# A change to a kernel

A Trainium2 kernel in raw Bass. Each change is traced through the code before it is run; then its result is given, and at the end why.

## The inputs

From the reference program:

~~~python
kernel_name = 'mk_adj_resnorm_d1_adj_r2_406f9f'
_drawn_inputs = setup_inputs
def setup_inputs(seed: int=0):
    np.random.seed(seed)
    _w = jnp.asarray
    def _rec_inputs():
        import jax
        import jax.numpy as jnp
        _gk = jax.random.key(seed)
        x = -0.0001538 + 1 * jax.random.normal(jax.random.fold_in(_gk, 1), (32, 256, 384), jnp.float32)
        _a = jax.random.bernoulli(jax.random.fold_in(_gk, 2), 0.0078125, (32, 256, 256))
        _af = _a.astype(jnp.float32)
        _af = _af * jax.random.uniform(jax.random.fold_in(_gk, 3), (32, 256, 256), jnp.float32, 0.05, 0.999992)
        adj = _af
        return (x, adj)
    x, adj = _rec_inputs()
    def _L0_gnn_setup():
        import jax, jax.numpy as jnp
        import numpy as np
        B, N, D, H = (8, 512, 384, 12)
        HD = D // H
        def _split_heads(x):
            b, n, _ = x.shape
            return x.reshape(b, n, H, HD).transpose(0, 2, 1, 3)
        key = jax.random.key(seed)
        ks = jax.random.split(key, 10)
        input_graph = jax.random.normal(ks[0], (B, N, D), dtype=jnp.float32)
        u = jax.random.uniform(ks[1], (B, N, N), dtype=jnp.float32)
        keep = jax.random.uniform(ks[2], (B, N, N)) < 0.15
        adj = jnp.where(keep, u, 0.0)
        s = 1.0 / np.sqrt(D)
        Wq = jax.random.normal(ks[3], (D, D), dtype=jnp.float32) * s
        bq = jnp.zeros((D,), dtype=jnp.float32)
        Wk = jax.random.normal(ks[4], (D, D), dtype=jnp.float32) * s
        bk = jnp.zeros((D,), dtype=jnp.float32)
        Wv = jax.random.normal(ks[5], (D, D), dtype=jnp.float32) * s
        bv = jnp.zeros((D,), dtype=jnp.float32)
        beta = jnp.asarray(0.1, dtype=jnp.float32)
        return {'input_graph': input_graph, 'adj': adj, 'Wq': Wq, 'bq': bq, 'Wk': Wk, 'bk': bk, 'Wv': Wv, 'bv': bv, 'beta': beta}
    _L0_gnn_all = _L0_gnn_setup()
    _L0_gnn_in = {k: v for k, v in _L0_gnn_all.items() if k in ('Wq', 'bq', 'Wk', 'bk', 'Wv', 'bv', 'beta')}
    del _L0_gnn_all
    return {'x': x, 'adj': adj, 'L0_gnn_Wq': _L0_gnn_in['Wq'], 'L0_gnn_bq': _L0_gnn_in['bq'], 'L0_gnn_Wk': _L0_gnn_in['Wk'], 'L0_gnn_bk': _L0_gnn_in['bk'], 'L0_gnn_Wv': _L0_gnn_in['Wv'], 'L0_gnn_bv': _L0_gnn_in['bv'], 'L0_gnn_beta': _L0_gnn_in['beta']}
def setup_inputs(seed=0):
    import zlib
    import numpy as np
    out = dict(_drawn_inputs(seed))
    spreads = {'L0_gnn_bq': (0.0, 0.322), 'L0_gnn_bk': (0.0, 0.8), 'L0_gnn_bv': (0.0, 0.1)}
    factors = {}
    for name, (base, spread) in spreads.items():
        noise = np.random.default_rng([zlib.crc32(name.encode()), seed]).standard_normal(out[name].shape)
        drawn = base * np.exp(spread * noise) if base else spread * noise
        out[name] = jnp.asarray(drawn.astype(out[name].dtype))
    for name, factor in factors.items():
        out[name] = (out[name] * factor).astype(out[name].dtype)
    return out
~~~

## The kernel

This version passes the check below.

~~~python
from contextlib import ExitStack
import concourse.bass as bass
from concourse import mybir
F32 = mybir.dt.float32
F32R = mybir.dt.float32r
I32 = mybir.dt.int32
ALU = mybir.AluOpType
ACT = mybir.ActivationFunctionType
P = 128
MASKED = -9.0e15
BIG = 3.0e38
EPS = 1e-5
RSQRT_SEED = 0x5F3759DF
NEWTON = 3
DMA = 16
def graph_attention_program(nc, x, adj, wq, bq, wk, bk, wv, bv, beta, out):
    B, N, D = x.shape
    HD = 32
    H = D // HD
    T = N // P
    C = D // P
    G = D // P
    J = P // HD
    NH = 4
    NX = 6
    XB = 5
    HV = 8
    NJ = 4
    NP = 8
    CHAIN = 4 * NEWTON + 2
    scale = float(HD) ** -0.5
    def by_blocks(n, h):
        return n < B - 1 and h % 3 != 2
    def jobs_of(n, h):
        if n < B - 1:
            jobs = {
                0: (("O", 1, n - 2),),
                1: (("X", 0, n + 2), ("K", 0, n + 1)),
                2: (("G", 1, n - 2), ("Q", 0, n + 1)),
                3: (("K", 1, n + 1),),
                4: (("O", 2, n - 2),),
                5: (("V", 0, n + 1),),
                6: (("G", 2, n - 2), ("Q", 1, n + 1)),
                7: (("X", 1, n + 2), ("Q", 2, n + 1)),
                8: (("O", 0, n - 1),),
                9: (("X", 2, n + 2), ("K", 2, n + 1)),
                10: (("G", 0, n - 1),),
                11: (("V", 1, n + 1),),
            }
        else:
            jobs = {
                0: (("O", 1, n - 2),),
                1: (("O", 2, n - 2),),
                2: (("G", 1, n - 2),),
                3: (("G", 2, n - 2),),
                5: (("O", 0, n),),
                7: (("G", 0, n),),
                8: (("O", 0, n - 1),),
                9: (("O", 1, n - 1),),
                10: (("G", 0, n - 1), ("G", 1, n - 1)),
                11: (("O", 2, n - 1), ("O", 1, n)),
            }
        turn = () if by_blocks(n, h) else (("T", h, n),)
        return turn + tuple(job for job in jobs.get(h, ()) if 0 <= job[2] < B)
    first_jobs = tuple(("X", c, 0) for c in range(C))
    first_jobs += tuple(("Q", g, 0) for g in range(G)) + (("K", 0, 0),)
    second_jobs = tuple(("K", g, 0) for g in range(1, G))
    second_jobs += tuple(("V", t, 0) for t in range(T)) + tuple(("X", c, 1) for c in range(C))
    last_jobs = (("G", 2, B - 2), ("G", 1, B - 1), ("O", 2, B - 1), ("G", 2, B - 1))
    ring = [*first_jobs, *second_jobs, *(job for n in range(B) for h in range(H) for job in jobs_of(n, h)), *last_jobs]
    place = {job: r for r, job in enumerate(ring)}
    turned_before = [0]
    for step in range(B * H):
        turned_before.append(turned_before[-1] + (not by_blocks(step // H, step % H)))
    heads_slot = {job[1:]: i % 2 for i, job in enumerate([job for job in ring if job[0] == "O"])}
    def on_act(job):
        return job[0] in "QVXO" or (job[0] == "T" and (job[2] < B - 1 or job[1] % 2 == 1))
    def on_dve(job):
        return job[0] in "KXG" or (job[0] == "T" and not on_act(job))
    act_taken, dve_taken = [0], [0]
    for job in ring:
        act_taken.append(act_taken[-1] + on_act(job))
        dve_taken.append(dve_taken[-1] + on_dve(job))
    x_v = x.rearrange("b (t p) d -> b p t d", p=P)
    adj_v = adj.rearrange("b (t p) k -> b p t k", p=P)
    out_v = out.rearrange("b (t p) d -> b p t d", p=P)
    ctx = ExitStack()
    with ctx:
        def sb(name, shape, dt=F32):
            return ctx.enter_context(nc.sbuf_tensor(name, shape, dt))
        def sem(name):
            return ctx.enter_context(nc.semaphore(name))
        blocks = sb("blocks", [P, 2, 2 * J, HV, T, HD])
        w_raw = blocks[:, 1, :, :, :, :].rearrange("p k h t q -> p (k h t q)")[:, 0:3 * C * D].rearrange(
            "p (n c d) -> p n c d", n=3, c=C)
        w_high = sb("w_high", [P, 3, C, D], F32R)
        w_low = sb("w_low", [P, 3, C, D], F32R)
        qk_bias = sb("qk_bias", [P, 2, G])
        bv_row = sb("bv_row", [P, D])
        beta_col = sb("beta_col", [P, 1])
        ident = sb("ident", [P, P])
        x_sb = sb("x_sb", [P, XB, T, D])
        adj_sb = sb("adj_sb", [P, 2, T, N])
        adj_beta = sb("adj_beta", [P, T, N])
        bias_sb = sb("bias_sb", [P, 2, T, N])
        xt_high = sb("xt_high", [P, 2, C, N], F32R)
        xt_low = sb("xt_low", [P, 2, C, N], F32R)
        qk = sb("qk", [P, 2, 2, G, N])
        v_sb = sb("v_sb", [P, 3, T, D])
        neg_scores = sb("neg_scores", [P, T * NH, N])
        neg_max = sb("neg_max", [P, 2, T, H])
        probs = sb("probs", [P, T * NX, N])
        row_sum = sb("row_sum", [P, 2, T, H])
        inv_sum = sb("inv_sum", [P, 2, T, H])
        probs_t = sb("probs_t", [P, NP, T, N])
        shuffled = sb("shuffled", [P, 2, T, J, HV, T, HD])
        heads_t = sb("heads_t", [P, 2, N])
        att = sb("att", [P, 2, T, D])
        y_sb = sb("y_sb", [P, T, D])
        stats = sb("stats", [P, T, 6])
        mean_var = sb("mean_var", [P, T, 2])
        var_eps = sb("var_eps", [P, T])
        half_bits = sb("half_bits", [P, T], I32)
        rstd = sb("rstd", [P, T])
        nt_a = sb("nt_a", [P, T])
        nt_b = sb("nt_b", [P, T])
        nt_c = sb("nt_c", [P, T])
        shift = sb("shift", [P, T])
        last_stats = sb("last_stats", [P, 2 * T, 6])
        last_mean_var = sb("last_mean_var", [P, 2 * T, 2])
        last_half = sb("last_half", [P, 2 * T], I32)
        last_var, last_rstd, last_a, last_b, last_shift = (
            sb(f"last_{name}", [P, 2 * T]) for name in ("var", "rstd", "a", "b", "shift"))
        o_sb = sb("o_sb", [P, 2, T, D])
        def bank(name):
            return ctx.enter_context(nc.psum_tensor(name, [P, 512], F32))
        s_bank = [bank(f"s_bank{j}") for j in range(J)]
        j_bank = [bank(f"j_bank{n}") for n in range(NJ)]
        w_in = [sem(f"w_in{n}") for n in range(3)]
        qk_bias_in = sem("qk_bias_in")
        small_in = sem("small_in")
        x_in = [sem(f"x_in{n}") for n in range(XB)]
        adj_in = [sem(f"adj_in{n}") for n in range(2)]
        out_done = [sem(f"out_done{n}") for n in range(2)]
        ident_zero = sem("ident_zero")
        ident_ready = sem("ident_ready")
        bias_scaled = sem("bias_scaled")
        w_high_ready = sem("w_high_ready")
        w_low_ready = sem("w_low_ready")
        job_ready = sem("job_ready")
        taken_a = sem("taken_a")
        taken_v = sem("taken_v")
        scores_ready = sem("scores_ready")
        max_ready = sem("max_ready")
        exp_ready = sem("exp_ready")
        blocks_ready = sem("blocks_ready")
        shuffled_in = [sem(f"shuffled_in{n}") for n in range(2)]
        inv_ready = sem("inv_ready")
        not_edge_ready = sem("not_edge_ready")
        adj_beta_ready = sem("adj_beta_ready")
        bias_ready = sem("bias_ready")
        res_ready = sem("res_ready")
        y_ready = sem("y_ready")
        stats_ready = sem("stats_ready")
        moments_ready = sem("moments_ready")
        var_ready = sem("var_ready")
        half_ready = sem("half_ready")
        chain = sem("chain")
        normed = sem("normed")
        last_chain = sem("last_chain")
        last_shift_ready = sem("last_shift_ready")
        last_normed_v = sem("last_normed_v")
        last_normed_a = sem("last_normed_a")
        passed_v, passed_p = sem("passed_v"), sem("passed_p")
        def wait(eng, s, value):
            if value > 0:
                eng.wait_ge(s, value)
        def wait_taken(eng, r):
            wait(eng, taken_a, act_taken[r + 1])
            wait(eng, taken_v, dve_taken[r + 1])
        def wait_job(eng, job):
            eng.wait_ge(job_ready, place[job] + 1)
        def place_of(n, h):
            if n == B - 1 and h < HV:
                half = shuffled[:, n % 2, :, :, :, :, :].rearrange("p k a h t q -> p (k a h t q)")
                return (half[:, h * T * N:(h + 1) * T * N].rearrange("p (k q) -> p k q", k=T), ("O", 2, n - 2))
            i = J * n + (h // 3 if n < B - 1 else h - HV)
            before = i - NP
            return (probs_t[:, i % NP, :, :], ("O", (3 * (before % J) + 2) // J, before // J) if before >= 0 else None)
        def wait_probs_free(eng, s):
            if s >= NX:
                before = s - NX
                if by_blocks(before // H, before % H):
                    wait(eng, blocks_ready, before + 1 - turned_before[before])
                else:
                    wait_job(eng, ("T", before % H, before // H))
        block = ctx.enter_context(nc.Block())
        @block.sync
        def _(sp):
            def load_w(n):
                sp.dma_start(w_raw[:, n, :, :], (wq, wk, wv)[n].rearrange("(c p) n -> p c n", p=P)).then_inc(w_in[n], DMA)
            def load_x(n):
                wait(sp, y_ready, n - XB + 1)
                sp.dma_start(x_sb[:, n % XB, :, :], x_v[n]).then_inc(x_in[n % XB], DMA)
            def load_adj(n):
                wait(sp, bias_ready, n - 1)
                sp.dma_start(adj_sb[:, n % 2, :, :], adj_v[n]).then_inc(adj_in[n % 2], DMA)
            def shuffle(n):
                sp.wait_ge(blocks_ready, HV * (n + 1))
                if n >= 2:
                    wait_job(sp, ("O", 2, n - 2))
                for c in range(J):
                    for a in range(J):
                        src = blocks[HD * a:HD * (a + 1), n % 2, c:2 * J:J, :, :, :]
                        sp.dma_start(shuffled[HD * c:HD * (c + 1), n % 2, :, a, :, :, :], src).then_inc(shuffled_in[n % 2], DMA)
            def store(n):
                sp.wait_ge(normed, T * (n + 1))
                sp.dma_start(out_v[n], o_sb[:, n % 2, :, :]).then_inc(out_done[n % 2], DMA)
            load_x(0)
            load_w(0)
            load_w(1)
            load_adj(0)
            load_w(2)
            load_x(1)
            load_adj(1)
            load_x(2)
            load_x(3)
            load_adj(2)
            for n in range(B - 1):
                shuffle(n)
                if n + 3 < B:
                    load_adj(n + 3)
                if n >= 3:
                    store(n - 3)
                if n + 4 < B:
                    load_x(n + 4)
            store(B - 4)
            store(B - 3)
            for i, n in ((0, B - 2), (1, B - 1)):
                sp.wait_ge(last_normed_v, i + 1)
                sp.dma_start(out_v[n, :, 0, :], o_sb[:, n % 2, 0, :]).then_inc(out_done[n % 2], DMA)
                sp.wait_ge(last_normed_a, i + 1)
                sp.dma_start(out_v[n, :, 1, :], o_sb[:, n % 2, 1, :]).then_inc(out_done[n % 2], DMA)
            for n in range(2):
                sp.wait_ge(out_done[n], DMA * (B // 2 - 1 + T))
        @block.tensor
        def _(pe):
            def project(kind, a, n, b):
                if a == 0 and kind in "QKV" and n == 0:
                    pe.wait_ge(w_high_ready, 1 + "QKV".index(kind))
                wait(pe, taken_v, dve_taken[place["X", C - 1, n] + 1])
                q = "QKV".index(kind)
                m = 0
                for wp, xp in ((w_high, xt_high), (w_high, xt_low), (w_low, xt_high)):
                    if wp is w_low and n == 0:
                        pe.wait_ge(w_low_ready, 1 + q)
                    for c in range(C):
                        if kind == "V":
                            mm = pe.matmul(b[:, 0:D], xp[:, n % 2, c, a * P:(a + 1) * P], wp[:, q, c, :],
                                           start=(m == 0), stop=(m == 3 * C - 1))
                        else:
                            mm = pe.matmul(b[:, 0:N], wp[:, q, c, a * P:(a + 1) * P], xp[:, n % 2, c, :],
                                           start=(m == 0), stop=(m == 3 * C - 1))
                        m += 1
                return mm
            def turn_x(c, n, b):
                if c == 0:
                    pe.wait_ge(x_in[n % XB], (n // XB + 1) * DMA)
                for t in range(T):
                    mm = pe.transpose(b[:, t * P:(t + 1) * P], x_sb[:, n % XB, t, c * P:(c + 1) * P], ident[:, :])
                return mm
            def values(g, n, b):
                if n < B - 1:
                    pe.wait_ge(shuffled_in[n % 2], (n // 2 + 1) * J * J * DMA)
                wait_taken(pe, max(place["T", h, n] for h in range(J * g, J * (g + 1)) if not by_blocks(n, h)))
                wait(pe, taken_a, act_taken[place["V", T - 1, n] + 1])
                for k in range(T):
                    for j in range(J):
                        h = J * g + j
                        if by_blocks(n, h):
                            probs_k = shuffled[:, n % 2, k, :, h - h // 3, :, :]
                        else:
                            probs_k = place_of(n, h)[0][:, k, :]
                            if n < B - 1:
                                probs_k = probs_k.rearrange("p (t a q) -> p a t q", t=T, a=J)
                        mm = pe.matmul(b[HD * j:HD * (j + 1), 0:N], v_sb[:, n % 3, k, h * HD:(h + 1) * HD],
                                       probs_k, start=(k == 0), stop=(k == T - 1))
                return mm
            def turn_heads(g, n, b):
                wait(pe, taken_a, act_taken[place["O", g, n] + 1])
                for t in range(T):
                    mm = pe.transpose(b[:, t * P:(t + 1) * P], heads_t[:, heads_slot[g, n], t * P:(t + 1) * P], ident[:, :])
                return mm
            def turn(h, n, b):
                s = H * n + h
                pe.wait_ge(exp_ready, T * (s + 1))
                for t in range(T):
                    for k in range(T):
                        mm = pe.transpose(b[:, k * N + t * P:k * N + (t + 1) * P],
                                          probs[:, (T * s + t) % (T * NX), k * P:(k + 1) * P], ident[:, :])
                return mm
            def run(job):
                kind, a, n = job
                r = place[job]
                b = j_bank[r % NJ]
                if r >= NJ:
                    wait_taken(pe, r - NJ)
                if kind == "T":
                    mm = turn(a, n, b)
                elif kind == "X":
                    mm = turn_x(a, n, b)
                elif kind == "O":
                    mm = values(a, n, b)
                elif kind == "G":
                    mm = turn_heads(a, n, b)
                else:
                    mm = project(kind, a, n, b)
                mm.then_inc(job_ready, 1)
            def scores(n, g):
                wait_taken(pe, place["K", g, n])
                wait(pe, max_ready, T * (H * n + J * g))
                for t in range(T):
                    for j in range(J):
                        rows = slice(HD * j, HD * (j + 1))
                        mm = pe.matmul(s_bank[j][:, t * N:(t + 1) * N], qk[rows, n % 2, 0, g, t * P:(t + 1) * P],
                                       qk[rows, n % 2, 1, g, :], start=True, stop=True)
                        if t == T - 1:
                            mm.then_inc(scores_ready, 1)
            pe.wait_ge(ident_ready, 1)
            for job in first_jobs:
                run(job)
            scores(0, 0)
            for job in second_jobs:
                run(job)
            for n in range(B):
                for h in range(H):
                    jobs = jobs_of(n, h)
                    if not by_blocks(n, h):
                        run(jobs[0])
                        jobs = jobs[1:]
                    for job in jobs:
                        run(job)
                    if h % J == 0:
                        if h < H - J:
                            scores(n, h // J + 1)
                        elif n + 1 < B:
                            scores(n + 1, 0)
            for job in last_jobs:
                run(job)
        @block.scalar
        def _(act):
            def exps(s):
                n, h = s // H, s % H
                wait_probs_free(act, s)
                for t in range(T):
                    act.wait_ge(max_ready, T * s + t + 1)
                    nc.scalar.activation(probs[:, (T * s + t) % (T * NX), :], neg_scores[:, (T * s + t) % (T * NH), :],
                                         ACT.Exp, bias=neg_max[:, n % 2, t, h:h + 1], scale=-1.0,
                                         accum_out=row_sum[:, n % 2, t, h:h + 1]).then_inc(exp_ready, 1)
            def take(job):
                kind, a, n = job
                if not on_act(job):
                    return
                b = j_bank[place[job] % NJ]
                wait_job(act, job)
                if kind == "T":
                    copy, left = place_of(n, a)
                    if left:
                        wait_job(act, left)
                    ins = nc.scalar.activation(copy, b[:, :].rearrange("p (k q) -> p k q", k=T),
                                               ACT.Identity)
                elif kind == "Q":
                    ins = nc.scalar.activation(qk[:, n % 2, 0, a, :], b[:, 0:N], ACT.Identity, bias=qk_bias[:, 0, a:a + 1])
                elif kind == "V":
                    ins = nc.scalar.activation(v_sb[:, n % 3, a, :], b[:, 0:D], ACT.Identity)
                elif kind == "X":
                    ins = nc.scalar.activation(xt_high[:, n % 2, a, :], b[:, 0:N], ACT.Identity)
                else:
                    heads, values = heads_t[:, heads_slot[a, n], :], b[:, 0:N]
                    if n < B - 1:
                        heads = heads.rearrange("p (t a q) -> p a t q", t=T, a=J)
                        values = values.rearrange("p (a t q) -> p a t q", t=T, a=J)
                    ins = nc.scalar.activation(heads, values, ACT.Identity)
                ins.then_inc(taken_a, 1)
            def weights_high(n):
                act.wait_ge(w_in[n], DMA)
                nc.scalar.activation(w_high[:, n, :, :], w_raw[:, n, :, :], ACT.Identity,
                                     scale=scale if n == 0 else 1.0).then_inc(w_high_ready, 1)
            with nc.allow_non_contiguous_dma("a few small biases"):
                for n, b in enumerate((bq, bk)):
                    act.dma_start(qk_bias[:, n, :], b.rearrange("(g p) -> p g", p=P)).then_inc(qk_bias_in, DMA)
                act.dma_start(beta_col[:, :], beta.to_broadcast([P, 1])).then_inc(small_in, DMA)
                act.dma_start(bv_row[:, :], bv.rearrange("(a d) -> a d", a=1).to_broadcast([P, D])).then_inc(small_in, DMA)
            for job in first_jobs[:C]:
                take(job)
            weights_high(0)
            act.wait_ge(bias_scaled, 1)
            take(first_jobs[C])
            weights_high(1)
            for job in first_jobs[C + 1:]:
                take(job)
            weights_high(2)
            for h in range(2):
                exps(h)
            for job in second_jobs:
                take(job)
            for n in range(B):
                for h in range(H):
                    s = H * n + h
                    if s + 2 < B * H:
                        exps(s + 2)
                    for job in jobs_of(n, h):
                        take(job)
            for job in last_jobs:
                take(job)
            act.wait_ge(last_shift_ready, 1)
            for i, n in ((0, B - 2), (1, B - 1)):
                act.wait_ge(out_done[n % 2], DMA * (B // 2 - 1))
                nc.scalar.activation(o_sb[:, n % 2, 1, :], att[:, n % 2, 1, :], ACT.Identity, scale=last_rstd[:, T * i + 1:T * i + 2],
                                     bias=last_shift[:, T * i + 1:T * i + 2]).then_inc(last_normed_a, 1)
        @block.vector
        def _(dve):
            def take_wait():
                dve.sem_inc(passed_v, 1)
            def maxima(s):
                n, h = s // H, s % H
                dve.wait_ge(scores_ready, s + 1)
                if h == 0:
                    dve.wait_ge(bias_ready, n + 1)
                for t in range(T):
                    wait(dve, exp_ready, T * (s - NH) + t + 1)
                    take_wait()
                    nc.vector.tensor_tensor_reduce(
                        neg_scores[:, (T * s + t) % (T * NH), :], s_bank[h % J][:, t * N:(t + 1) * N],
                        bias_sb[:, n % 2, t, :], -1.0, BIG, ALU.add, ALU.min,
                        neg_max[:, n % 2, t, h:h + 1]).then_inc(max_ready, 1)
            def take(job):
                kind, a, n = job
                if not on_dve(job):
                    return
                b = j_bank[place[job] % NJ]
                if kind == "T":
                    wait_job(dve, job)
                    copy, left = place_of(n, a)
                    if left:
                        wait_job(dve, left)
                    ins = nc.vector.tensor_copy(copy, b[:, :].rearrange("p (k q) -> p k q", k=T))
                elif kind == "K":
                    wait_job(dve, job)
                    ins = nc.vector.tensor_scalar(qk[:, n % 2, 1, a, :], b[:, 0:N], qk_bias[:, 1, a:a + 1], None, ALU.add)
                elif kind == "X":
                    dve.wait_ge(taken_a, act_taken[place[job] + 1])
                    ins = nc.vector.tensor_tensor(xt_low[:, n % 2, a, :], b[:, 0:N], xt_high[:, n % 2, a, :].bitcast(F32),
                                                  ALU.subtract)
                else:
                    wait_job(dve, job)
                    dve.wait_ge(inv_ready, G * n + a + 1)
                    wait(dve, y_ready, n - 1)
                    ins = nc.vector.tensor_tensor(
                        att[:, n % 2, :, a * P:(a + 1) * P].rearrange("p t (j d) -> p t j d", j=J),
                        b[:, 0:N].rearrange("p (t j d) -> p t j d", t=T, j=J),
                        inv_sum[:, n % 2, :, J * a:J * (a + 1)].unsqueeze(3).to_broadcast([P, T, J, HD]), ALU.mult)
                ins.then_inc(taken_v, 1)
            def turn_blocks(n, h):
                dve.wait_ge(exp_ready, T * (H * n + h + 1))
                if h == 0 and n >= 2:
                    dve.wait_ge(shuffled_in[n % 2], n // 2 * J * J * DMA)
                slot = T * (H * n + h) % (T * NX)
                nc.vector.transpose(blocks[:, n % 2, :, h - h // 3, :, :].rearrange("p k t q -> p t k q"),
                                    probs[:, slot:slot + T, :].rearrange("p t (k q) -> p t k q", q=HD)).then_inc(blocks_ready, 1)
            def invert(n, g):
                dve.wait_ge(exp_ready, T * (H * n + J * (g + 1)))
                nc.vector.reciprocal(inv_sum[:, n % 2, :, J * g:J * (g + 1)],
                                     row_sum[:, n % 2, :, J * g:J * (g + 1)]).then_inc(inv_ready, 1)
            def edges(n):
                dve.wait_ge(adj_in[n % 2], (n // 2 + 1) * DMA)
                nc.vector.tensor_scalar(bias_sb[:, n % 2, :, :], adj_sb[:, n % 2, :, :], 0.0, MASKED,
                                        ALU.is_le, ALU.mult).then_inc(not_edge_ready, 1)
            def moments(n, t):
                if t == 0:
                    dve.wait_ge(y_ready, n + 1)
                nc.vector.bn_stats(stats[:, t, :], y_sb[:, t, :]).then_inc(stats_ready, 1)
            def gather_moments(n):
                wait(dve, normed, T * n)
                for t in range(T):
                    dve.wait_ge(stats_ready, T * n + t + 1)
                    take_wait()
                    nc.vector.bn_aggr(mean_var[:, t, :], stats[:, t, :]).then_inc(moments_ready, 1)
            def seed(n):
                dve.wait_ge(var_ready, n + 1)
                nc.vector.tensor_scalar(half_bits[:, :], var_eps[:, :].bitcast(I32), 1, None,
                                        ALU.logical_shift_right).then_inc(half_ready, 1)
            def norm_last():
                step = [0]
                lasts = ((0, B - 2), (1, B - 1))
                def link(ins, after=True):
                    step[0] += 1
                    ins.then_inc(last_chain, 1)
                    if after:
                        dve.wait_ge(last_chain, step[0])
                        take_wait()
                for i, n in lasts:
                    if i == 1:
                        for job in last_jobs[2:]:
                            take(job)
                    dve.wait_ge(taken_v, max(dve_taken[place["G", g, n] + 1] for g in range(G)))
                    dve.wait_ge(res_ready, n + 1)
                    y = att[:, n % 2, :, :]
                    link(nc.vector.tensor_tensor(y, y, x_sb[:, n % XB, :, :], ALU.add))
                    for t in range(T):
                        link(nc.vector.bn_stats(last_stats[:, T * i + t, :], y[:, t, :]), t == T - 1)
                    for t in range(T):
                        link(nc.vector.bn_aggr(last_mean_var[:, T * i + t, :], last_stats[:, T * i + t, :]), t == T - 1)
                link(nc.vector.tensor_scalar(last_var[:, :], last_mean_var[:, :, 1], 1.0, EPS, ALU.mult, ALU.add))
                link(nc.vector.tensor_scalar(last_half[:, :], last_var[:, :].bitcast(I32), 1, None,
                                             ALU.logical_shift_right))
                link(nc.vector.tensor_scalar(last_rstd[:, :].bitcast(I32), last_half[:, :], -1.0, float(RSQRT_SEED),
                                             ALU.mult, ALU.add))
                for _ in range(NEWTON):
                    link(nc.vector.scalar_tensor_tensor(last_a[:, :], last_rstd[:, :], -0.5, last_rstd[:, :],
                                                        ALU.mult, ALU.mult))
                    link(nc.vector.tensor_tensor(last_b[:, :], last_a[:, :], last_var[:, :], ALU.mult))
                    link(nc.vector.scalar_tensor_tensor(last_rstd[:, :], last_b[:, :], 1.5, last_rstd[:, :],
                                                        ALU.add, ALU.mult))
                nc.vector.scalar_tensor_tensor(last_shift[:, :], last_mean_var[:, :, 0], -1.0, last_rstd[:, :],
                                               ALU.mult, ALU.mult).then_inc(last_shift_ready, 1)
                dve.wait_ge(last_shift_ready, 1)
                take_wait()
                for i, n in lasts:
                    dve.wait_ge(out_done[n % 2], DMA * (B // 2 - 1))
                    take_wait()
                    nc.vector.tensor_scalar(o_sb[:, n % 2, 0, :], att[:, n % 2, 0, :], last_rstd[:, T * i:T * i + 1],
                                            last_shift[:, T * i:T * i + 1], ALU.mult, ALU.add).then_inc(last_normed_v, 1)
            def weights_low(n):
                dve.wait_ge(w_high_ready, n + 1)
                if n == 0:
                    ins = nc.vector.scalar_tensor_tensor(w_low[:, n, :, :], w_raw[:, n, :, :], scale,
                                                         w_high[:, n, :, :].bitcast(F32), ALU.mult, ALU.subtract)
                else:
                    ins = nc.vector.tensor_tensor(w_low[:, n, :, :], w_raw[:, n, :, :], w_high[:, n, :, :].bitcast(F32),
                                                  ALU.subtract)
                ins.then_inc(w_low_ready, 1)
            for job in first_jobs[:C]:
                take(job)
            dve.wait_ge(qk_bias_in, 2 * DMA)
            nc.vector.tensor_scalar(qk_bias[:, 0, :], qk_bias[:, 0, :], scale, None, ALU.mult).then_inc(bias_scaled, 1)
            weights_low(0)
            edges(0)
            weights_low(1)
            for job in first_jobs[C:]:
                take(job)
            maxima(0)
            take(second_jobs[0])
            maxima(1)
            take(second_jobs[1])
            weights_low(2)
            for s in range(2, J):
                maxima(s)
            for job in second_jobs[2:]:
                take(job)
            for n in range(B):
                for h in range(H):
                    s = H * n + h
                    if h % J == 1:
                        for ahead in (s + 3, s + 4):
                            if ahead < B * H:
                                maxima(ahead)
                        for job in jobs_of(n, h):
                            take(job)
                    elif h % J == 2:
                        for job in jobs_of(n, h):
                            if job[0] in "TG":
                                take(job)
                    if h % J in (2, 3) and s + 4 < B * H:
                        maxima(s + 4)
                    if by_blocks(n, h):
                        turn_blocks(n, h)
                    if h == 0 and n + 1 < B:
                        edges(n + 1)
                    if h % J == 0:
                        if h > 0:
                            invert(n, h // J - 1)
                        elif n >= 1:
                            invert(n - 1, G - 1)
                    if h == 10 and n >= 2:
                        for t in range(T):
                            moments(n - 2, t)
                        gather_moments(n - 2)
                    if h == 11 and n >= 2:
                        seed(n - 2)
                    if h % J != 1:
                        for job in jobs_of(n, h):
                            if h % J != 2 or job[0] not in "TG":
                                take(job)
            invert(B - 1, G - 1)
            for job in last_jobs[:2]:
                take(job)
            norm_last()
        @block.gpsimd
        def _(pool):
            def take_wait():
                pool.sem_inc(passed_p, 1)
            nc.gpsimd.memset(ident[:, :], 0.0).then_inc(ident_zero, 1)
            pool.wait_ge(ident_zero, 1)
            nc.gpsimd.affine_select(out=ident[:, :], in_=ident[:, :], compare_op=ALU.not_equal, fill=1.0, base=0,
                                    pattern=[[-1, P]], channel_multiplier=1).then_inc(ident_ready, 1)
            pool.wait_ge(small_in, 2 * DMA)
            def bias(n):
                pool.wait_ge(adj_in[n % 2], (n // 2 + 1) * DMA)
                wait(pool, bias_ready, n)
                take_wait()
                nc.gpsimd.tensor_scalar(adj_beta[:, :, :], adj_sb[:, n % 2, :, :], 0.0, beta_col[:, 0:1],
                                        ALU.max, ALU.mult).then_inc(adj_beta_ready, 1)
                pool.wait_ge(adj_beta_ready, n + 1)
                pool.wait_ge(not_edge_ready, n + 1)
                nc.gpsimd.tensor_tensor(bias_sb[:, n % 2, :, :], adj_beta[:, :, :], bias_sb[:, n % 2, :, :],
                                        ALU.add).then_inc(bias_ready, 1)
            def residual(n):
                pool.wait_ge(x_in[n % XB], (n // XB + 1) * DMA)
                pool.wait_ge(job_ready, place["X", C - 1, n] + 1)
                nc.gpsimd.tensor_tensor(x_sb[:, n % XB, :, :], x_sb[:, n % XB, :, :],
                                        bv_row[:, :].unsqueeze(1).to_broadcast([P, T, D]), ALU.add).then_inc(res_ready, 1)
            def add_residual(n):
                pool.wait_ge(taken_v, max(dve_taken[place["G", g, n] + 1] for g in range(G)))
                pool.wait_ge(res_ready, n + 1)
                wait(pool, normed, T * n)
                nc.gpsimd.tensor_tensor(y_sb[:, :, :], att[:, n % 2, :, :], x_sb[:, n % XB, :, :], ALU.add).then_inc(y_ready, 1)
            def layer_norm(n):
                step = [0]
                def link(ins):
                    step[0] += 1
                    ins.then_inc(chain, 1)
                    pool.wait_ge(chain, CHAIN * n + step[0])
                    take_wait()
                pool.wait_ge(moments_ready, T * (n + 1))
                take_wait()
                nc.gpsimd.tensor_scalar(var_eps[:, :], mean_var[:, :, 1], 1.0, EPS, ALU.mult, ALU.add).then_inc(var_ready, 1)
                pool.wait_ge(var_ready, n + 1)
                pool.wait_ge(half_ready, n + 1)
                take_wait()
                link(nc.gpsimd.tensor_scalar(rstd[:, :].bitcast(I32), half_bits[:, :], -1.0, float(RSQRT_SEED),
                                             ALU.mult, ALU.add))
                for _ in range(NEWTON):
                    link(nc.gpsimd.tensor_tensor(nt_a[:, :], rstd[:, :], rstd[:, :], ALU.mult))
                    link(nc.gpsimd.tensor_tensor(nt_b[:, :], nt_a[:, :], var_eps[:, :], ALU.mult))
                    link(nc.gpsimd.tensor_scalar(nt_c[:, :], nt_b[:, :], -0.5, 1.5, ALU.mult, ALU.add))
                    link(nc.gpsimd.tensor_tensor(rstd[:, :], rstd[:, :], nt_c[:, :], ALU.mult))
                link(nc.gpsimd.tensor_tensor(shift[:, :], mean_var[:, :, 0], rstd[:, :], ALU.mult))
                assert step[0] == CHAIN
                wait(pool, out_done[n % 2], (n // 2) * DMA)
                take_wait()
                for t in range(T):
                    nc.gpsimd.tensor_scalar(o_sb[:, n % 2, t, :], y_sb[:, t, :], rstd[:, t:t + 1], shift[:, t:t + 1],
                                            ALU.mult, ALU.subtract).then_inc(normed, 1)
            bias(0)
            residual(0)
            for n in range(B):
                if n + 1 < B:
                    bias(n + 1)
                if n + 1 < B:
                    residual(n + 1)
                if n >= 2:
                    add_residual(n - 2)
                    layer_norm(n - 2)
_INS = ["x", "adj", "L0_gnn_Wq", "L0_gnn_bq", "L0_gnn_Wk", "L0_gnn_bk", "L0_gnn_Wv", "L0_gnn_bv", "L0_gnn_beta"]
def kernel(**inputs):
    import numpy as _np
    import concourse.bacc as _bacc
    from concourse import mybir as _mybir
    from concourse.bass_utils import run_bass_kernel_spmd as _run
    nc = _bacc.Bacc("TRN2", target_bir_lowering=False, num_devices=1)
    arrays, args = {}, []
    for name in _INS:
        a = _np.ascontiguousarray(inputs[name])
        if a.ndim == 0 or name.endswith("beta"):
            a = a.reshape(1, 1)
        arrays[f"in_{name}_dram"] = a
        args.append(nc.dram_tensor(f"in_{name}_dram", a.shape, _mybir.dt.from_np(a.dtype), kind="ExternalInput").ap())
    shape = inputs["x"].shape
    args.append(nc.dram_tensor("out_0_dram", shape, _mybir.dt.float32, kind="ExternalOutput").ap())
    graph_attention_program(nc, *args)
    r = _run(nc, [arrays], core_ids=[0])
    return r.results[0]["out_0_dram"]
~~~

## The check

Each version is built for the chip and then run in the instruction-level simulator with its race detector on. The run must end, and the outputs must be finite and agree with the reference within bounds. A version can fail by a data race, a semaphore race, a deadlock, NaN or inf, wrong values, a read of memory that it has not written, or a refusal by the build. The simulator fills memory that was never written with NaN and refuses most reads of bytes that still belong to an earlier tile.

## Change 1, to the kernel above

~~~diff
--- before.py
+++ after.py
@@ -22,15 +22,15 @@
     G = D // P
     J = P // HD
     NH = 4
-    NX = 6
+    NX = 5
     XB = 5
-    HV = 8
+    HV = 10
     NJ = 4
-    NP = 8
+    NP = 4
     CHAIN = 4 * NEWTON + 2
     scale = float(HD) ** -0.5
     def by_blocks(n, h):
-        return n < B - 1 and h % 3 != 2
+        return n < B - 1 and h < HV
     def jobs_of(n, h):
         if n < B - 1:
             jobs = {
@@ -39,9 +39,9 @@
                 2: (("G", 1, n - 2), ("Q", 0, n + 1)),
                 3: (("K", 1, n + 1),),
                 4: (("O", 2, n - 2),),
-                5: (("V", 0, n + 1),),
-                6: (("G", 2, n - 2), ("Q", 1, n + 1)),
-                7: (("X", 1, n + 2), ("Q", 2, n + 1)),
+                5: (("X", 1, n + 2), ("Q", 1, n + 1)),
+                6: (("G", 2, n - 2), ("Q", 2, n + 1)),
+                7: (("V", 0, n + 1),),
                 8: (("O", 0, n - 1),),
                 9: (("X", 2, n + 2), ("K", 2, n + 1)),
                 10: (("G", 0, n - 1),),
@@ -74,9 +74,9 @@
         turned_before.append(turned_before[-1] + (not by_blocks(step // H, step % H)))
     heads_slot = {job[1:]: i % 2 for i, job in enumerate([job for job in ring if job[0] == "O"])}
     def on_act(job):
-        return job[0] in "QVXO" or (job[0] == "T" and (job[2] < B - 1 or job[1] % 2 == 1))
+        return job[0] in "QKVXO" or (job[0] == "T" and (job[2] < B - 1 or job[1] % 2 == 1))
     def on_dve(job):
-        return job[0] in "KXG" or (job[0] == "T" and not on_act(job))
+        return job[0] in "XG" or (job[0] == "T" and not on_act(job))
     act_taken, dve_taken = [0], [0]
     for job in ring:
         act_taken.append(act_taken[-1] + on_act(job))
@@ -101,7 +101,6 @@
         ident = sb("ident", [P, P])
         x_sb = sb("x_sb", [P, XB, T, D])
         adj_sb = sb("adj_sb", [P, 2, T, N])
-        adj_beta = sb("adj_beta", [P, T, N])
         bias_sb = sb("bias_sb", [P, 2, T, N])
         xt_high = sb("xt_high", [P, 2, C, N], F32R)
         xt_low = sb("xt_low", [P, 2, C, N], F32R)
@@ -116,7 +115,6 @@
         shuffled = sb("shuffled", [P, 2, T, J, HV, T, HD])
         heads_t = sb("heads_t", [P, 2, N])
         att = sb("att", [P, 2, T, D])
-        y_sb = sb("y_sb", [P, T, D])
         stats = sb("stats", [P, T, 6])
         mean_var = sb("mean_var", [P, T, 2])
         var_eps = sb("var_eps", [P, T])
@@ -184,9 +182,9 @@
             if n == B - 1 and h < HV:
                 half = shuffled[:, n % 2, :, :, :, :, :].rearrange("p k a h t q -> p (k a h t q)")
                 return (half[:, h * T * N:(h + 1) * T * N].rearrange("p (k q) -> p k q", k=T), ("O", 2, n - 2))
-            i = J * n + (h // 3 if n < B - 1 else h - HV)
-            before = i - NP
-            return (probs_t[:, i % NP, :, :], ("O", (3 * (before % J) + 2) // J, before // J) if before >= 0 else None)
+            i = (H - HV) * n + h - HV
+            left = ("O", h // J, n - NP // (H - HV))
+            return (probs_t[:, i % NP, :, :], left if left in place else None)
         def wait_probs_free(eng, s):
             if s >= NX:
                 before = s - NX
@@ -272,13 +270,14 @@
             def values(g, n, b):
                 if n < B - 1:
                     pe.wait_ge(shuffled_in[n % 2], (n // 2 + 1) * J * J * DMA)
-                wait_taken(pe, max(place["T", h, n] for h in range(J * g, J * (g + 1)) if not by_blocks(n, h)))
+                if not by_blocks(n, J * g + J - 1):
+                    wait_taken(pe, place["T", J * g + J - 1, n])
                 wait(pe, taken_a, act_taken[place["V", T - 1, n] + 1])
                 for k in range(T):
                     for j in range(J):
                         h = J * g + j
                         if by_blocks(n, h):
-                            probs_k = shuffled[:, n % 2, k, :, h - h // 3, :, :]
+                            probs_k = shuffled[:, n % 2, k, :, h, :, :]
                         else:
                             probs_k = place_of(n, h)[0][:, k, :]
                             if n < B - 1:
@@ -369,8 +368,9 @@
                         wait_job(act, left)
                     ins = nc.scalar.activation(copy, b[:, :].rearrange("p (k q) -> p k q", k=T),
                                                ACT.Identity)
-                elif kind == "Q":
-                    ins = nc.scalar.activation(qk[:, n % 2, 0, a, :], b[:, 0:N], ACT.Identity, bias=qk_bias[:, 0, a:a + 1])
+                elif kind in "QK":
+                    q = "QK".index(kind)
+                    ins = nc.scalar.activation(qk[:, n % 2, q, a, :], b[:, 0:N], ACT.Identity, bias=qk_bias[:, q, a:a + 1])
                 elif kind == "V":
                     ins = nc.scalar.activation(v_sb[:, n % 3, a, :], b[:, 0:D], ACT.Identity)
                 elif kind == "X":
@@ -400,9 +400,11 @@
             for job in first_jobs[C + 1:]:
                 take(job)
             weights_high(2)
-            for h in range(2):
-                exps(h)
-            for job in second_jobs:
+            exps(0)
+            for job in second_jobs[:2]:
+                take(job)
+            exps(1)
+            for job in second_jobs[2:]:
                 take(job)
             for n in range(B):
                 for h in range(H):
@@ -445,9 +447,6 @@
                     if left:
                         wait_job(dve, left)
                     ins = nc.vector.tensor_copy(copy, b[:, :].rearrange("p (k q) -> p k q", k=T))
-                elif kind == "K":
-                    wait_job(dve, job)
-                    ins = nc.vector.tensor_scalar(qk[:, n % 2, 1, a, :], b[:, 0:N], qk_bias[:, 1, a:a + 1], None, ALU.add)
                 elif kind == "X":
                     dve.wait_ge(taken_a, act_taken[place[job] + 1])
                     ins = nc.vector.tensor_tensor(xt_low[:, n % 2, a, :], b[:, 0:N], xt_high[:, n % 2, a, :].bitcast(F32),
@@ -455,7 +454,7 @@
                 else:
                     wait_job(dve, job)
                     dve.wait_ge(inv_ready, G * n + a + 1)
-                    wait(dve, y_ready, n - 1)
+                    wait(dve, normed, T * (n - 1))
                     ins = nc.vector.tensor_tensor(
                         att[:, n % 2, :, a * P:(a + 1) * P].rearrange("p t (j d) -> p t j d", j=J),
                         b[:, 0:N].rearrange("p (t j d) -> p t j d", t=T, j=J),
@@ -466,7 +465,7 @@
                 if h == 0 and n >= 2:
                     dve.wait_ge(shuffled_in[n % 2], n // 2 * J * J * DMA)
                 slot = T * (H * n + h) % (T * NX)
-                nc.vector.transpose(blocks[:, n % 2, :, h - h // 3, :, :].rearrange("p k t q -> p t k q"),
+                nc.vector.transpose(blocks[:, n % 2, :, h, :, :].rearrange("p k t q -> p t k q"),
                                     probs[:, slot:slot + T, :].rearrange("p t (k q) -> p t k q", q=HD)).then_inc(blocks_ready, 1)
             def invert(n, g):
                 dve.wait_ge(exp_ready, T * (H * n + J * (g + 1)))
@@ -479,7 +478,7 @@
             def moments(n, t):
                 if t == 0:
                     dve.wait_ge(y_ready, n + 1)
-                nc.vector.bn_stats(stats[:, t, :], y_sb[:, t, :]).then_inc(stats_ready, 1)
+                nc.vector.bn_stats(stats[:, t, :], att[:, n % 2, t, :]).then_inc(stats_ready, 1)
             def gather_moments(n):
                 wait(dve, normed, T * n)
                 for t in range(T):
@@ -547,16 +546,11 @@
             weights_low(0)
             edges(0)
             weights_low(1)
-            for job in first_jobs[C:]:
-                take(job)
             maxima(0)
-            take(second_jobs[0])
-            maxima(1)
-            take(second_jobs[1])
             weights_low(2)
-            for s in range(2, J):
+            for s in range(1, J):
                 maxima(s)
-            for job in second_jobs[2:]:
+            for job in second_jobs:
                 take(job)
             for n in range(B):
                 for h in range(H):
@@ -606,14 +600,12 @@
                                     pattern=[[-1, P]], channel_multiplier=1).then_inc(ident_ready, 1)
             pool.wait_ge(small_in, 2 * DMA)
             def bias(n):
-                pool.wait_ge(adj_in[n % 2], (n // 2 + 1) * DMA)
-                wait(pool, bias_ready, n)
-                take_wait()
-                nc.gpsimd.tensor_scalar(adj_beta[:, :, :], adj_sb[:, n % 2, :, :], 0.0, beta_col[:, 0:1],
+                pool.wait_ge(not_edge_ready, n + 1)
+                nc.gpsimd.tensor_scalar(adj_sb[:, n % 2, :, :], adj_sb[:, n % 2, :, :], 0.0, beta_col[:, 0:1],
                                         ALU.max, ALU.mult).then_inc(adj_beta_ready, 1)
                 pool.wait_ge(adj_beta_ready, n + 1)
-                pool.wait_ge(not_edge_ready, n + 1)
-                nc.gpsimd.tensor_tensor(bias_sb[:, n % 2, :, :], adj_beta[:, :, :], bias_sb[:, n % 2, :, :],
+                take_wait()
+                nc.gpsimd.tensor_tensor(bias_sb[:, n % 2, :, :], adj_sb[:, n % 2, :, :], bias_sb[:, n % 2, :, :],
                                         ALU.add).then_inc(bias_ready, 1)
             def residual(n):
                 pool.wait_ge(x_in[n % XB], (n // XB + 1) * DMA)
@@ -623,8 +615,7 @@
             def add_residual(n):
                 pool.wait_ge(taken_v, max(dve_taken[place["G", g, n] + 1] for g in range(G)))
                 pool.wait_ge(res_ready, n + 1)
-                wait(pool, normed, T * n)
-                nc.gpsimd.tensor_tensor(y_sb[:, :, :], att[:, n % 2, :, :], x_sb[:, n % XB, :, :], ALU.add).then_inc(y_ready, 1)
+                nc.gpsimd.tensor_tensor(att[:, n % 2, :, :], att[:, n % 2, :, :], x_sb[:, n % XB, :, :], ALU.add).then_inc(y_ready, 1)
             def layer_norm(n):
                 step = [0]
                 def link(ins):
@@ -650,7 +641,7 @@
                 wait(pool, out_done[n % 2], (n // 2) * DMA)
                 take_wait()
                 for t in range(T):
-                    nc.gpsimd.tensor_scalar(o_sb[:, n % 2, t, :], y_sb[:, t, :], rstd[:, t:t + 1], shift[:, t:t + 1],
+                    nc.gpsimd.tensor_scalar(o_sb[:, n % 2, t, :], att[:, n % 2, t, :], rstd[:, t:t + 1], shift[:, t:t + 1],
                                             ALU.mult, ALU.subtract).then_inc(normed, 1)
             bias(0)
             residual(0)
~~~

### Trace

1. Hunks in order.
 - `NX` 6→5 (`probs` slots), `HV` 8→10 (`blocks`, `shuffled`, `w_raw` view), `NP` 8→4 (`probs_t`); `by_blocks` becomes `h < HV`.
 - `jobs_of`: V0, X1, Q1, Q2 change places among h=5, 6, 7.
 - K moves from `on_dve` to `on_act`, and its take moves to ScalarE.
 - `adj_beta` and `y_sb` go; `adj_sb` and `att` are used in place.
 - `place_of`, `values` and the `blocks` indices follow the new split.
 - Prologue orders change on ScalarE and VectorE.
 - G waits on `normed` instead of `y_ready`; `bias` and `add_residual` lose waits.

2. Space, per partition, with T=2, N=256, D=384, C=G=3, J=4, H=12, B=32. `blocks` is 2·8·HV·2·32·4 = 4096·HV bytes: 32768→40960. `shuffled` has the same size: +8192. `probs` is T·NX·1024: 12288→10240. `probs_t` is NP·2048: 16384→8192. `adj_beta` −2048, `y_sb` −3072. Net: +16384−2048−8192−5120 = +1024. The sum is needed.
 - w_high and w_low 9216, qk_bias 24, bv_row 1536, beta 4, ident 512, x_sb 15360, adj 4096, bias 4096, xt_high and xt_low 12288, qk 12288, v_sb 9216, neg_scores 8192, neg_max 192, probs 10240, row_sum and inv_sum 384, probs_t 8192, heads_t 2048, att 6144, o_sb 6144, blocks and shuffled 81920, smalls under 500.
 - Total about 192.6 KB = 188 KiB, under 208 KiB. It fits.

3. `w_raw` lies in `blocks[:,1]`: 8·10·2·32 = 5120 floats, needing 3456. The first write to `blocks` slot 1 is `turn_blocks(1, 0)` on VectorE. Its readers are `weights_high` on ScalarE and `weights_low` on VectorE. `weights_low(2)` waits `w_high_ready >= 3`, and `blocks(1)` follows on `exp_ready >= 26`, which comes after those ScalarE reads. Closed.

4. T jobs now exist for h=10, 11 when n<31, and for all h when n=31. `place_of`: i = 2n+h−10, modulo 4; `left = ("O", h//4, n-2)`, that is O2 of n−2. For n=31 and h≥10, i = 62, 63 → slots 2, 3, last used by n=29 (58, 59 → 2, 3). O2 of 29 is at n=31, h=1, before T10. For n<31, O2 of n−2 runs at h=4. Closed. At n=31 and h<10, the copies take 10·512 = 5120 floats of `shuffled[:,1]`, each waiting O2 of 29.
 - But T(0,31) and T(1,31) come in the ring where? At n=31, h=0: T0, O1(29). h=1: T1, O2(29). T0 waits for `job_ready` past O2(29), while PE continues from T0 to O1, T1 and O2 with NJ=4 banks. T0 at place r; O1 r+1; T1 r+2; O2 r+3, needing bank (r+3)%4, last used by r−1, not r. So `wait_taken(r−1)` suffices. O1's needs concern r−3 and T1's r−2. O2 also waits for V of 29, taken long ago. O2 needs `heads_t` only in its take.
 - `wait_taken(r−1)` asks for `dve_taken` through r−1 and `act_taken` through r−1. T0 (h even, n=31) is on VectorE at r, so it is not counted. The previous code had the same shape, and no extra job enters here. T1 waits `exp_ready >= 2(s+1)`, s=373; ScalarE issues `exps(s+2)` before the takes at step s, and exp of 373 came at step 371. Fine.

5. `probs` slots: `wait_probs_free(s)`, s≥5, before = s−5. If by blocks, waits `blocks_ready` ≥ before+1−`turned_before[before]`: the count of block turns including before. Otherwise it waits for T's job on PE.
 - ScalarE at step s runs `exps(s+2)` needing turn s−3. VectorE's `turn_blocks(s−3)` occurs in step s−3. T(h, n) at step s−3 is run on PE. So ScalarE does not lead by more than its dependencies.
 - VectorE `maxima(s+4)` needs `exp_ready` of s+4−4 = s, t. exps(s) needs turn s−5. Order on VectorE at step h%4==1: maxima(s+3), maxima(s+4) precede `turn_blocks(s)`. maxima(s+4) needs exp s, which needs turn s−5: done. Exp s also needs ScalarE to pass the takes of step s−3 and earlier, which need PE jobs.

6. Does PE block ScalarE there? PE runs `scores(n, g+1)` after the jobs at h%4==0, waiting `max_ready` ≥ 2·(12n+4g') with g' the next group, so maxima through s+3, where s is 4-aligned. VectorE issues maxima(s+3) in step s−1 (h%4==3). It needs exp(s−1), issued on ScalarE at step s−3. Scores also wait for K(g', n) taken by ScalarE.
 - `wait_taken(place K)` needs all takes before K. For group 0 of n+1: at n, h=8, K0(n+1) was taken at h=1. For K1 at h=0: K1(n) was h=3 of n−1. K2(n), h=9 of n−1. Fine.
 - Now maxima(s+4) at step s≡1 needs scores from PE after step s−1, matching. ScalarE `exps(s+2)` at step s≡2 needs max of s+2 ≡ 0 next group, done by VectorE at step s−1≡1. At step s≡1 exps(s+2) needs max s+2≡3, done at step s−2≡3. Good.

7. In-step order: VectorE at h%4==1 does maxima(s+3), (s+4), then takes. X1(n+2) now sits at h=5 with Q1 behind it. PE runs X1 into a bank needing r−4 taken. VectorE's X take waits `taken_a` from ScalarE's X take. At step 5 ScalarE first runs exps(s+2), whose max came from VectorE step s−2. maxima(s+4) on VectorE waits `exp_ready` of s, issued on ScalarE at step s−2, and scores at PE step s−1. No cycle. h=6: VectorE takes G2 before maxima. G2 is on PE at step 6 and waits `taken_a` of O2 at h=4. Then G waits `normed >= 2(n'−1)`, n' = n−2.

8. G(a, n') waits `normed` of block n'−2. G0 for n' runs at step (n'+1, h=10), on VectorE. layer_norm(n'−2) needs moments(n'−2), issued at n = n', h=10, and seed at n=n', h=11. G0(n') at n'+1, h=10: both were issued earlier. Pool: residual, add_residual(n'−2), layer_norm at loop n=n', which first runs bias(n'+1), needing `edges(n'+1)` at step (n', 0). Good.
 - At the tail, n=31: G0(31) at h=7, needing `normed` ≥ 60, block 29. Moments(29) are issued at n=31, h=10, after h=7. Is that a cycle? For `n==B-1` h=7 holds ("G", 0, n) with n=31: `wait(dve, normed, T*(31-1))` = 60, meaning blocks 0..29 normed. VectorE is in order and would wait at h=7 for 60, which requires moments(29), `gather_moments(29)` and seed(29), all on VectorE at h=10 and 11 of n=31.

9. Test that. `take(job)` with h=7: h%4=3, so the takes run at the end of step 7 through `if h % J != 1`. `jobs_of(31, 7)` = T7 and ("G", 0, 31); G is `on_dve`. Before, the wait was `y_ready >= 30`, met by GpSimd's `add_residual(29)`, which needs G2(29), taken at h=3. Now it needs `normed` = 2 per layer_norm call; layer_norms run for n−2 = 0..29, total 60, so all of them including 29. The last one waits `moments_ready >= 60` and `half_ready >= 30`. Moments for block 29 come at n=31, h=10, behind the blocked instruction in VectorE's stream. The wait can never be met.
 - Could `normed` reach 60 another way? Only `layer_norm` increments it. With 29 layers done it stands at 58.

10. Remaining places, briefly. `bias` drops the wait on `adj_in`, but `not_edge_ready` implies it and orders VectorE's `adj_sb` read before the in-place write. `load_adj(n)` waits `bias_ready >= n−1`, after the last read. `bias_sb` writes by `edges(n+1)` at step (n, 0) follow maxima(n−1) on VectorE. `bn_stats` on `att` follows `y_ready`.
 - Prologue: PE's `first_jobs` end with K0, and `scores(0,0)` waits for it. VectorE no longer takes K, and ScalarE takes K0 after Q jobs. maxima(0) needs exp nothing; `exps(0)` precedes K1, K2, and PE runs K1 after scores. `w_low_ready` 3 for V follows maxima(0). Closed.

11. The forecast is a certain hang at the last block, on every schedule: VectorE's G0(31) waits for `normed` 60 while the moments of block 29 stand behind it. No earlier fault appeared.

Verdict before the run: it deadlocks (chance of passing: 4 in 100).

### Result

The version deadlocked.

~~~text
DeadlockException: Deadlock detected!
simulate(): machine quiescent with 8 timeline(s) still parked — deadlock:
  Core 0: PL waits for DVE, DVE waits for PL.
  Core 0: PL is stuck at I-17101 (EventSemaphore, just before kernel.py:628): moments_ready (Sem135) is 58 and must be >= 60. DVE I-15149 (BNStatsAggregate, kernel.py:487) would add 1, but comes 13 instructions after I-15126, where DVE is stuck; 1 more instruction would add to it.
  Core 0: DVE is stuck at I-15126 (TensorTensor, kernel.py:458): normed (Sem139) is 58 and must be >= 60. PL I-17150 (TensorScalarPtr, kernel.py:644) would add 1, but comes 32 instructions after I-17101, where PL is stuck; 1 more instruction would add to it.
  Core 0: SP is stuck at I-791 (DMACopy, kernel.py:216): normed (Sem139) is 58 and must be >= 60. PL I-17150 (TensorScalarPtr, kernel.py:644) would add 1, but comes 32 instructions after I-17101, where PL is stuck; 1 more instruction would add to it.
  Core 0: PE is stuck at I-7478 (EventSemaphore, just before kernel.py:285): taken_v (Sem121) is 190 and must be >= 191. DVE I-15126 (TensorTensor, kernel.py:458) would add 1, but DVE is stuck at it; 7 more instructions would add to it.
  Core 0: ACT is stuck at I-10580 (Activation, kernel.py:383): job_ready (Sem119) is 607 and must be >= 608. PE I-7486 (Matmult, kernel.py:285) would add 1, but comes 8 instructions after I-7478, where PE is stuck; 10 more instructions would add to it.
~~~

## Trying a fix

Step 9 found it. VectorE's I-15126 is G0(31), waiting for `normed` 60 at 58; the Pool's I-17101 waits for `moments_ready` 60 at 58, behind it. The `att` wait is needed, so the last block must issue `moments(29)`, `gather_moments(29)` and `seed(29)` before h=7.

~~~diff
--- before.py
+++ after.py
@@ -577,9 +577,9 @@
                         elif n >= 1:
                             invert(n - 1, G - 1)
-                    if h == 10 and n >= 2:
+                    if h == (4 if n == B - 1 else 10) and n >= 2:
                         for t in range(T):
                             moments(n - 2, t)
                         gather_moments(n - 2)
-                    if h == 11 and n >= 2:
+                    if h == (5 if n == B - 1 else 11) and n >= 2:
                         seed(n - 2)
                     if h % J != 1:
~~~

At n=31, G2(29) is taken at h=3, so `add_residual(29)` can feed the moments at h=4 and the seed at h=5; `normed` then reaches 60 for G0(31) at h=7. The Pool also needs 14 stores on `out_done[1]`, whose last, `store(27)`, waits only for `normed` 56 and finished block turns. Counts and space stay the same. The risk is a race or a wrong value in the tail that the hang hid; none was found there. Chance of passing: 87 in 100.

The patched version passed the check.

The run confirms that the deadlock is gone and the outputs agree; neither changed line ran alone, and the patched version was not run on a chip. The patch cures the fault and keeps the reuse of `att`. VectorE now waits for `y_ready` 30 soon after G2(29). "must issue" "before h=7" is too strict: ahead of step 7's takes is enough. "waits only for `normed` 56 and finished block turns" is false: `shuffle(30)`, ahead of `store(27)`, also waits for O2(28).

## Why change 1 failed

The rule comes from the code and the message: a wait may not need an increment that stands behind it in its own queue. Before the change, `y_sb` held the layer norm's input, so G's destination was free once `add_residual` had read it, and G's wait needed nothing later on VectorE. The Trainium skill's PSUM page calls the VectorE and GpSimd queues strict FIFO, so a chip would hang too (not run).

The trace in hindsight. The forecast of a deadlock was right; steps 8 and 9 decided it. Step 2 is false at "w_high and w_low 9216": each is 3·3·384·4 = 13824 bytes, 27648 together. "Total about 192.6 KB = 188 KiB" is therefore wrong too: the buffers sum to 210868 bytes, about 205.9 KiB, leaving 2124 bytes under 208 KiB. It still fits, and the program reached the simulator, which settles the space doubt. The orders in steps 4 to 7 held: the patched version keeps them and ran to the end.

To carry over. When a buffer is removed and another takes its place by being reused, the wait before that buffer's next write may have to move to a later semaphore: for every trip, and above all for those where the job table differs, check that the needed increments do not depend on instructions behind the wait in the same queue.
